# A change to a kernel

A Trainium2 kernel in raw Bass. Each change is traced through the code before it is run; then its result is given, and at the end why.

## The inputs

The reference program's inputs, by name, type and shape:

~~~text
x: float32 [50000, 256]
src: int32 [12500]
dst: int32 [12500]
edge_attr_256: float32 [12500, 256]
edge_weight: float32 [12500]
L0_gnn_W: float32 [2, 256, 256]
L0_gnn_bias: float32 [256]
L1_gnn_W: float32 [256, 8, 32]
L1_gnn_att_src: float32 [8, 32]
L1_gnn_att_dst: float32 [8, 32]
L1_gnn_bias: float32 [256]
L2_gnn_W1: float32 [256, 256]
L2_gnn_b1: float32 [256]
L2_gnn_W2: float32 [256, 256]
L2_gnn_b2: float32 [256]
L3_gnn_w_loop: float32 [256, 256]
L3_gnn_w_in: float32 [256, 256]
L3_gnn_loop_rel: float32 [1, 256]
L3_gnn_w_bias: float32 [256]
L3_gnn_bn_gamma: float32 [256]
L3_gnn_bn_beta: float32 [256]
~~~

## The kernel

This version passes the check below. Parts that the changes do not touch are left out, as marked.

~~~python
from contextlib import ExitStack
import concourse.bass as bass
import numpy as np
from concourse import mybir
from concourse.alu_op_type import AluOpType as ALU
P = 128
N = 50000
E = 12500
D = 256
H = D // P
HEADS = 8
TILES = 4
GROUP = TILES * P
# ... lines 14 to 16 left out
EDGE_PAD = EDGE_GROUPS * GROUP
# ... lines 18 to 33 left out
    def __init__(self, turn, offset, span=RING):
        self.turn, self.offset, self.span = turn, offset, span
        self.parity = offset % 2
    def times(self, per, plus=0):
        return self.turn * (self.span * per) + (self.offset * per + plus)
    def back(self, k):
        if isinstance(self.turn, int) and self.offset < k:
            return None
        return Step(self.turn, self.offset - k, self.span)
class Signal:
    def __init__(self, nc, ctx, name, per, ring):
        self.per, self.ring = per, ring
        self.sems = [ctx.enter_context(nc.semaphore(f"{name}_{i}")) for i in range(ring)]
        self.base = [0] * ring
    def sem(self, step):
        return self.sems[step.offset % self.ring]
    def at(self, step):
        i = step.offset % self.ring
        return self.sems[i], step.turn * (self.per * step.span // self.ring) + (
            self.base[i] + self.per * (step.offset // self.ring + 1))
# ... lines 54 to 56 left out
def pipeline(eng, n, stages, span=RING):
# ... lines 58 to 61 left out
        for lag, stage in stages:
# ... lines 63 to 72 left out
def gnn_kernel(nc, x, src, dst, edge_attr, edge_weight, w_hops, bias0, w_gat, att_src, att_dst, bias1,
               w1_t, b1, w2_t, b2, w_loop, w_in, loop_rel, w_bias, bn_gamma, bn_beta,
               identity, to_freq, attr_to_freq, from_freq_t, head_rows, out):
    def dram(name, shape, dt=F32):
        return nc.dram_tensor(name, shape, dt).ap()
# ... lines 78 to 97 left out
    g_edge_columns = dram("g_edge_columns", (EDGE_GROUPS, P, H * GROUP))
    score_dst = dram("score_dst", (HEADS, EDGE_PAD))
    score_src = dram("score_src", (HEADS, EDGE_PAD))
    score_max = dram("score_max", (HEADS, EDGE_PAD))
# ... lines 102 to 107 stand in the diff
    g_node_columns = dram("g_node_columns", (NODE_GROUPS, P, H * GROUP))
# ... lines 109 to 112 left out
        at = (NODE_GROUPS - 1) * GROUP
# ... lines 114 to 119 left out
    with ctx:
# ... lines 121 to 126 left out
        def link(eng, ins):
            count["chain"] += 1
            ins.then_inc(chain, 1)
            eng.wait_ge(chain, count["chain"])
        def move(eng, *pairs):
            for to, of in pairs:
                eng.dma_start(to, of).then_inc(loads, 16)
                count["loads"] += 16
            eng.wait_ge(loads, count["loads"])
        def tensors(stack):
            count["phase"] += 1
            phase = count["phase"]
            def sb(name, shape, dt=F32):
                return stack.enter_context(nc.sbuf_tensor(f"{name}_p{phase}", shape, dt))
            return sb
        sb = tensors(ctx)
        psum_a = ctx.enter_context(nc.psum_tensor("psum_a", [P, H, GROUP], F32))
        psum_b = ctx.enter_context(nc.psum_tensor("psum_b", [P, H, GROUP], F32))
        psum_c = ctx.enter_context(nc.psum_tensor("psum_c", [P, H, GROUP], F32))
        psum_d = ctx.enter_context(nc.psum_tensor("psum_d", [P, H, GROUP], F32))
# ... lines 147 to 159 left out
        w_hop1 = sb("w_hop1", [P, H, D])
# ... lines 161 to 167 stand in the diff
        w_self = sb("w_self", [P, H, D])
# ... lines 169 to 180 left out
        with ExitStack() as own:
# ... lines 182 to 203 left out
            attr_to = sb("attr_to", [P, H, 3 * P])
            b_row = sb("b_row", [1, 2, D])
            b_rest = sb("b_rest", [1, D])
            b_cut = sb("b_cut", [1, 3, D], BF16)
# ... lines 208 to 213 stand in the diff
            degree = sb("degree", [1, EDGE_PAD])
# ... lines 215 to 217 left out
            attr_f = [sb(f"attr_f{i}", [P, 3, GROUP]) for i in range(2)]
            full = E // P
            rest = E - full * P
# ... lines 221 to 237 left out
                def _(pool):
                    pool.iota(slot_col[:], [[P, EDGE_TILES]], base=0, channel_multiplier=1)
            with nc.Block() as block:
                @block.sync
                def _(sp):
# ... lines 243 to 245 left out
                    move(sp, (ident[:], identity),
# ... lines 247 to 255 left out
                         (rel_twice[:, 0:D], loop_rel), (rel_twice[:, D:2 * D], loop_rel),
# ... lines 257 to 263 stand in the diff
                @block.scalar
                def _(act):
                    with nc.allow_non_contiguous_dma(reason="one value per partition"):
                        for to, of in ((bias1_col, bias1), (wbias_col, w_bias), (gamma_col, bn_gamma), (beta_col, bn_beta)):
                            act.dma_start(to[:], of.rearrange("o (k p) -> p (o k)", p=P)).then_inc(chain, 16)
                            count["chain"] += 16
                    act.wait_ge(chain, count["chain"])
            with nc.Block() as block:
                @block.sync
                def _(sp):
                    move(sp, (slot_of_node[N:NODE_PAD].rearrange("(o q) i -> o (q i)", o=1), zero_i[:]),
                         *((circ[:, k, :], bass.AP(rel_twice.tensor, k * P, [[1, P], [1, D]])) for k in range(H)))
                @block.vector
                def _(dve):
# ... lines 278 to 285 left out
                    dve.tensor_scalar(reset_back_b[:], next_b[:], FAR, -FAR, ALU.mult, ALU.add)
                    dve.tensor_scalar(limit_b[:], next_b[:], -2 * FAR, FAR, ALU.mult, ALU.add)
                    link(dve, dve.scalar_tensor_tensor(last_f[:], next_b[:], float(NO_NODE), dst_f[:], ALU.mult, ALU.add))
                    for att, v in ((att_s, gat_vs), (att_d, gat_vd)):
# ... lines 290 to 295 stand in the diff
                    for cut in range(3):
                        link(dve, dve.tensor_copy(b_cut[:, cut, :], b_rest[:]))
                        link(dve, dve.tensor_copy(b_wide[:], b_cut[:, cut, :]))
                        link(dve, dve.tensor_tensor(b_rest[:], b_rest[:], b_wide[:], ALU.subtract))
# ... lines 300 to 315 left out
                def _(sp):
                    move(sp, *((flags.rearrange("o (t p) -> (o t) p", p=P), rows[:]) for flags, rows in (
                             (same_flags, same_b), (next_flags, next_b), (reset_flags, reset_b),
                             (reset_back_flags, reset_back_b), (limit_flags, limit_b))),
                         (row_cuts.rearrange("(o c) d -> o c d", o=1), b_cut[:]))
# ... lines 321 to 331 left out
                def _(sp):
                    move(sp, (same[:], same_flags.to_broadcast([P, EDGE_PAD])), (reset_back[:], reset_back_flags),
                         (bias_cuts[:, 0:D], row_cuts), (bias_cuts[:, D:2 * D], row_cuts))
# ... lines 335 to 353 left out
            with nc.Block() as block:
# ... lines 355 to 403 left out
                def _(pe):
                    def turn_attr(st):
# ... lines 406 to 411 left out
# ... lines 412 to 422 stand in the diff
                @block.scalar
                def _(act):
                    def columns_out(st):
# ... lines 426 to 428 left out
                        act.activation(attr_c[st.parity][:], psum_a[:], ACT.Copy).then_inc(attr_out.sem(st), 1)
                    def freq_out(st):
# ... lines 431 to 438 stand in the diff
                @block.sync
                def _(sp):
                    move(sp, (norm_row.rearrange("(o t) p -> o (t p)", o=1), degree[:]))
                    move(sp, (norm_t[:], norm_row))
            with nc.Block() as block:
                @block.scalar
                def _(act):
                    link(act, act.activation(norm_t[:], norm_t[:], ACT.Sqrt))
            with nc.Block() as block:
                @block.vector
                def _(dve):
                    link(dve, dve.tensor_scalar(norm_t[:], norm_t[:], 1.0, None, ALU.max))
                    link(dve, dve.reciprocal(norm_t[:], norm_t[:]))
            with nc.Block() as block:
                @block.tensor
                def _(pe):
                    link(pe, pe.transpose(psum_a[:, 0, 0:EDGE_TILES], norm_t[:], ident[0:EDGE_TILES, 0:EDGE_TILES]))
            with nc.Block() as block:
                @block.vector
                def _(dve):
                    link(dve, dve.tensor_copy(norm_col[:], psum_a[:, 0, 0:EDGE_TILES]))
            with nc.Block() as block:
                @block.vector
                def _(dve):
                    link(dve, dve.memset(src_slot[:], NO_SLOT))
                @block.sync
                def _(sp):
                    move(sp, (node_slot[:].rearrange("p (g j) -> p g j", j=TILES),
                              slot_of_node.rearrange("(g p j) o -> p g (j o)", p=P, j=TILES)))
            with nc.Block() as block:
                @block.vector
                def _(dve):
                    link(dve, dve.tensor_copy(node_slot_f[:], node_slot[:]))
                    link(dve, dve.tensor_scalar(lone[:], node_slot_f[:], float(NO_SLOT), None, ALU.is_equal))
        class Norm:
            def __init__(self, sb, name, rows, rows_ready, psum, taken, scale=None, weight=None):
# ... lines 475 to 488 left out
                self.inv_done = signal(f"{name}_scaled_inv_done", 3) if scale else signal(f"{name}_inv_done", 2)
                self.h_done = signal(f"{name}_h_done")
# ... lines 491 to 530 stand in the diff
                if st.back(2):
                    dve.wait_ge(*self.turned.at(st.back(2)))
                rows = self.rows[st.offset % len(self.rows)]
# ... lines 534 to 537 left out
            def normalise_relu(self, act, st):
                b = st.parity
                act.wait_ge(*self.inv_done.at(st))
# ... lines 541 to 546 left out
            def weigh(self, dve, st):
# ... lines 548 to 553 left out
            def turn(self, pe, st):
# ... lines 555 to 558 left out
                for k in range(H):
# ... lines 560 to 565 stand in the diff
                    last = pe.matmul(to[:, j // 2, (j % 2) * D:(j % 2 + 1) * D], columns[:, k, j * P:(j + 1) * P],
# ... lines 567 to 583 left out
        class Tail:
# ... lines 585 to 598 left out
            def slope(self, act, st):
# ... lines 600 to 603 left out
                act.activation(self.leaky[b][:], pair_rows(psum_b), ACT.Copy, scale=SLOPE).then_inc(self.slope_done.sem(st), 1)
            def leak(self, dve, st):
                b = st.parity
                dve.wait_ge(*self.slope_done.at(st))
                dve.tensor_tensor(self.leaky[b][:], pair_rows(psum_b), self.leaky[b][:], ALU.max).then_inc(self.leaky_done.sem(st), 1)
            def square_up(self, act, st):
                b = st.parity
                act.wait_ge(*self.leaky_done.at(st))
                sem, value = self.length_done.at(st)
                for j in range(TILES):
                    last = act.activation(self.square[b][:, j, :], self.leaky[b][:, j, :], ACT.Square, accum_out=self.total[b][:, j:j + 1])
# ... lines 615 to 629 stand in the diff
                if self.base_ready:
# ... lines 631 to 638 left out
        with ExitStack() as own:
# ... lines 640 to 670 left out
            with nc.Block() as block:
# ... lines 672 to 731 left out
                def _(act):
# ... lines 733 to 737 left out
                    def g_out(st):
# ... lines 739 to 742 left out
                        act.activation(gc[st.parity][:], psum_d[:], ACT.Copy).then_inc(gc_done.sem(st), 1)
                    def h3_out(st):
                        act.wait_ge(*norm3.turned.at(st))
                        if st.back(2):
                            act.wait_ge(*g_done.at(st.back(2)))
                        act.activation(h3c[st.parity][:], psum_c[:], ACT.Relu).then_inc(h3c_done.sem(st), 1)
                    def shorten(st):
                        b = st.parity
                        act.wait_ge(*tail.inv_done.at(st))
                        for j in range(TILES):
                            last = act.activation(tail.leaky[b][:, j, :], tail.leaky[b][:, j, :], ACT.Copy,
                                                  scale=tail.inv[b][:, j:j + 1])
                        last.then_inc(scaled.sem(st), 1)
                    pipeline(act, n, [(9, g_out), (8, h3_out), (5, shorten),
                                      (2, lambda st: norm2.deviation(act, st)),
                                      (3, h2_out),
                                      (4, lambda st: tail.slope(act, st)),
                                      (6, lambda st: norm3.deviation(act, st)),
                                      (4, lambda st: tail.square_up(act, st))])
                @block.vector
                def _(dve):
                    def stats(st):
                        dve.wait_ge(*gc_done.at(st))
                        for k in range(H):
                            last = dve.bn_stats(node_stats[:, k, bass.ds(st.times(6), 6)], gc[st.parity][:, k, :])
                        last.then_inc(g_stats.sem(st), 1)
# ... lines 769 to 782 stand in the diff
                @block.tensor
                def _(pe):
                    def product(st):
                        pe.wait_ge(*h2c_done.at(st))
                        if st.back(1):
                            pe.wait_ge(*tail.leaky_done.at(st.back(1)))
                        for half in range(2):
                            pe.matmul(psum_b[:, half, :], ones_cuts[:], bias_cuts[:], start=True, stop=False, skip_group_check=True)
                        rows_product(pe, psum_b, h2c[st.parity], w1, start=False).then_inc(y_done.sem(st), 1)
# ... lines 792 to 878 left out
        two = range(2)
        with ExitStack() as own:
# ... lines 881 to 890 left out
            norm = Norm(sb, "norm", None, None, psum_a, None, weight=tile_weight)
# ... lines 892 to 900 left out
            with nc.Block() as block:
# ... lines 902 to 913 left out
                def _(act):
                    def back(st):
                        act.wait_ge(*back_turned.at(st))
                        if st.back(2):
                            act.wait_ge(*hop_stored.at(st.back(2)))
                        act.activation(rows_back[st.parity][:], pair_rows(psum_c), ACT.Copy).then_inc(back_done.sem(st), 1)
                    pipeline(act, n, [(2, lambda st: norm.normalise_relu(act, st)), (5, back), (1, lambda st: norm.deviation(act, st))])
                @block.vector
                def _(dve):
                    def add_up(st):
# ... lines 924 to 928 left out
                        dve.tensor_tensor(part[b][:], pair_rows(psum_b), dst_rows.rows[st.offset % RING][:], ALU.add).then_inc(added_up.sem(st), 1)
# ... lines 930 to 937 stand in the diff
                        pe.wait_ge(*sums.done.at(st))
# ... lines 939 to 941 left out
                        turn_back(pe, psum_c, sums.columns[st.parity]).then_inc(back_turned.sem(st), 1)
                        rows_product(pe, psum_b, sums.columns[st.parity], w_hop0).then_inc(product_done.sem(st), 1)
# ... lines 944 to 961 left out
        with ExitStack() as own:
# ... lines 963 to 984 left out
                def _(sp):
                    move(sp, (limit[:], limit_flags.to_broadcast([HEADS, EDGE_PAD])))
            with nc.Block() as block:
                @block.gpsimd
                def _(pool):
                    pipeline(pool, n, [(0, lambda st: hop_rows.fetch(pool, st))])
# ... lines 991 to 1000 left out
                def _(dve):
                    def weigh(st):
# ... lines 1003 to 1009 left out
                    def add_up(st):
# ... lines 1011 to 1016 left out
                        dve.tensor_tensor(x1[b][:], pair_rows(psum_b), part[b][:], ALU.add).then_inc(x1_done.sem(st), 1)
                    def out_score(st):
                        dve.wait_ge(*score_done.at(st))
                        if st.back(2):
# ... lines 1021 to 1028 stand in the diff
                        pe.wait_ge(*weighted.at(st))
                        if st.back(1):
                            pe.wait_ge(*sums.done.at(st.back(1)))
# ... lines 1032 to 1035 left out
                    def product(st):
                        pe.wait_ge(*sums.done.at(st))
# ... lines 1038 to 1064 left out
        with ExitStack() as own:
# ... lines 1066 to 1084 left out
                def _(sp):
                    move(sp, (reset[:], reset_flags.to_broadcast([HEADS, EDGE_PAD])))
            with nc.Block() as block:
                @block.gpsimd
                def _(pool):
                    pipeline(pool, n, [(1, lambda st: src_rows.overlay(pool, st))])
                @block.scalar
                def _(act):
# ... lines 1093 to 1097 left out
                    def out_score(st):
# ... lines 1099 to 1106 left out
                def _(dve):
                    def out_gat(st):
# ... lines 1109 to 1111 left out
                        dve.tensor_copy(gat[st.parity][:], psum_b[:]).then_inc(gat_out.sem(st), 1)
                    def highest_so_far(st):
# ... lines 1114 to 1118 left out
                            dve.wait_ge(*highest_done.at(st.back(1)))
# ... lines 1120 to 1126 stand in the diff
                        pe.wait_ge(*h1c_done.at(st))
# ... lines 1128 to 1132 left out
                        columns_product(pe, psum_b, gat_w, h1c[st.parity]).then_inc(gat_done.sem(st), 1)
                    pipeline(pe, n, [(4, lambda st: norm.turn(pe, st)), (5, product)])
                @block.sync
                def _(sp):
# ... lines 1137 to 1142 left out
                    def store_highest(st):
                        sp.wait_ge(*highest_done.at(st))
                        sp.dma_start(score_max[:, bass.ds(st.times(GROUP), GROUP)], highest[st.parity][:]).then_inc(highest_stored.sem(st), 16)
# ... lines 1146 to 1150 left out
        with ExitStack() as own:
            sb = tensors(own)
            cuts = P // HEADS
# ... lines 1154 to 1159 stand in the diff
                @block.sync
                def _(sp):
                    move(sp, (both[0:HEADS, :], score_max), (both[HEADS:2 * HEADS, :], score_dst),
                         (reset_back[:], reset_back_flags.to_broadcast([2 * HEADS, EDGE_PAD])))
            with nc.Block() as block:
                @block.vector
                def _(dve):
                    link(dve, dve.tensor_tensor_scan(both[:, ::-1], reset_back[:, ::-1], both[:, ::-1], -FAR, ALU.add, ALU.max))
            with nc.Block() as block:
                @block.sync
                def _(sp):
                    move(sp, (spread_rows, both[:]))
                    move(sp, (e[:], in_cuts(score_src)), (high[:], in_cuts(spread_rows[0:HEADS])),
                         (gain[:], in_cuts(spread_rows[HEADS:2 * HEADS])))
            with nc.Block() as block:
                @block.vector
                def _(dve):
                    dve.tensor_tensor(e[:], e[:], gain[:], ALU.add)
                    link(dve, dve.tensor_tensor(high[:], high[:], gain[:], ALU.add))
                    dve.scalar_tensor_tensor(e[:], e[:], SLOPE, e[:], ALU.mult, ALU.max)
                    link(dve, dve.scalar_tensor_tensor(high[:], high[:], SLOPE, high[:], ALU.mult, ALU.max))
                    link(dve, dve.tensor_tensor(e[:], e[:], high[:], ALU.subtract))
            with nc.Block() as block:
                @block.scalar
                def _(act):
                    link(act, act.activation(e[:], e[:], ACT.Exp))
            with nc.Block() as block:
                @block.sync
# ... lines 1188 to 1194 stand in the diff
            with nc.Block() as block:
                @block.sync
                def _(sp):
                    move(sp, (inv_rows, both[0:HEADS, :]))
                    move(sp, (e[:], in_cuts(inv_rows)))
            with nc.Block() as block:
                @block.vector
# ... lines 1202 to 1211 stand in the diff
            exps_landed = signal("exps_landed", 16, ring=2)
            invs_landed = signal("invs_landed", 16, ring=2)
# ... lines 1214 to 1221 left out
            x2e_stored = signal("x2e_stored", 16, ring=2)
# ... lines 1223 to 1230 stand in the diff
            x2e = [sb(f"x2e{i}", [P, TILES, D]) for i in two]
            h2c = [sb(f"h2c{i}", [P, H, GROUP]) for i in two]
            sums = Sums(sb, "gat", message, message_done, [divided])
            norm = Norm(sb, "norm", x2e, x2e_done, psum_d, h2c_done)
            with nc.Block() as block:
                @block.scalar
                def _(act):
                    def relu(st):
                        i = st.parity
                        act.wait_ge(*divided.at(st))
                        sem, value = relu_done.at(st)
# ... lines 1242 to 1244 left out
                    def h2_out(st):
                        act.wait_ge(*norm.turned.at(st))
                        if st.back(2):
                            act.wait_ge(*h2c_stored.at(st.back(2)))
                        act.activation(h2c[st.parity][:], psum_d[:], ACT.Copy).then_inc(h2c_done.sem(st), 1)
                    pipeline(act, n, [(5, lambda st: norm.normalise_relu(act, st)), (6, h2_out),
                                      (4, lambda st: norm.deviation(act, st)), (2, relu)])
                @block.vector
                def _(dve):
                    def weigh(st):
                        i = st.parity
                        dve.wait_ge(*gat_landed.at(st))
                        dve.wait_ge(*exps_spread.at(st))
                        dve.tensor_tensor(message[i][:], gat[i][:], psum_a[:], ALU.mult).then_inc(message_done.sem(st), 1)
                    def divide(st):
                        i = st.parity
                        dve.wait_ge(*sums.done.at(st))
# ... lines 1262 to 1264 left out
                        dve.tensor_tensor(ratio[i][:], sums.columns[i][:], psum_b[:], ALU.mult).then_inc(divided.sem(st), 1)
                    def add_up(st):
# ... lines 1267 to 1269 left out
                        if st.back(2):
# ... lines 1271 to 1278 stand in the diff
                        pe.wait_ge(*landed.at(st))
# ... lines 1280 to 1283 left out
                        last.then_inc(done.sem(st), 1)
                    def back(st):
                        pe.wait_ge(*relu_done.at(st))
                        if st.back(1):
                            pe.wait_ge(*x2e_done.at(st.back(1)))
                        turn_back(pe, psum_c, ratio[st.parity]).then_inc(back_turned.sem(st), 1)
# ... lines 1290 to 1293 left out
                def _(sp):
                    def load(st):
# ... lines 1296 to 1307 stand in the diff
                            sp.wait_ge(*x2e_done.at(st.back(2)))
                        sp.dma_start(part[i][:], edge_groups(x1_rows)[st.times(1)]).then_inc(part_landed.sem(st), 16)
# ... lines 1310 to 1321 left out
        with ExitStack() as own:
# ... lines 1323 to 1337 left out
            norm = Norm(sb, "norm", None, None, psum_a, None, weight=tile_weight)
# ... lines 1339 to 1342 left out
            norm3 = Norm(sb, "norm3", None, None, psum_c, h3c_done)
            tail = Tail(sb, y_done, part, part_landed, [x3_stored, x3_sent, norm3.h_done])
            norm3.rows, norm3.rows_ready = tail.x3, tail.x3_done
            with nc.Block() as block:
# ... lines 1347 to 1363 left out
                def _(act):
                    def h3_out(st):
                        act.wait_ge(*norm3.turned.at(st))
                        if st.back(2):
                            act.wait_ge(*h3c_stored.at(st.back(2)))
                        act.activation(h3c[st.parity][:], psum_c[:], ACT.Copy).then_inc(h3c_done.sem(st), 1)
                    pipeline(act, n, [(6, lambda st: tail.slope(act, st)), (9, h3_out),
                                      (3, lambda st: norm.normalise_relu(act, st)), (6, lambda st: tail.square_up(act, st)),
                                      (2, lambda st: norm.deviation(act, st)), (8, lambda st: norm3.normalise_relu(act, st)),
                                      (7, lambda st: norm3.deviation(act, st))])
                @block.vector
                def _(dve):
                    def interact(st):
                        i = st.parity
                        dve.wait_ge(*sums.done.at(st))
                        dve.wait_ge(*h2c_landed.at(st))
                        if st.back(2):
# ... lines 1381 to 1391 stand in the diff
                        pe.wait_ge(*side_done.at(st))
                        if st.back(1):
                            pe.wait_ge(*tail.leaky_done.at(st.back(1)))
# ... lines 1395 to 1397 left out
                        rows_product(pe, psum_b, side[st.parity], w2, start=False).then_inc(y_done.sem(st), 1)
# ... lines 1399 to 1422 left out
        with ExitStack() as own:
# ... lines 1424 to 1449 left out
                def _(sp):
                    move(sp, (nxt[:], next_flags.to_broadcast([P, EDGE_PAD])))
            with nc.Block() as block:
# ... lines 1453 to 1473 left out
                def _(dve):
                    def multiply(st):
# ... lines 1476 to 1482 left out
                    def mask(st):
# ... lines 1484 to 1491 left out
                    def stats(st):
                        i = st.parity
                        dve.wait_ge(*g_masked.at(st))
# ... lines 1495 to 1502 stand in the diff
                    def transform(st):
# ... lines 1504 to 1506 left out
                        columns_product(pe, psum_c, freq, hsc[st.parity]).then_inc(freq_done.sem(st), 1)
                    def from_freq(st):
                        i = st.parity
                        pe.wait_ge(*sums.done.at(st))
# ... lines 1511 to 1557 left out
                def _(act):
                    link(act, act.activation(var[:], var[:], ACT.Sqrt, bias=eps_bn[:]))
# ... lines 1560 to 1608 left out
                    def _(pe):
                        def back(st):
                            pe.wait_ge(*tanh_done.at(st))
                            if st.back(2):
                                pe.wait_ge(*out_done.at(st.back(2)))
                            turn_back(pe, psums[st.parity], act_c[st.parity]).then_inc(out_turned.sem(st), 1)
                        pipeline(pe, n, [(1, back)])
# ... lines 1616 to 1660 left out
def constants():
# ... lines 1662 to 1669 left out
    attr_to_freq = np.concatenate([cos, -sin, real]).T
    by_sum = 2 * cos / D
    by_sum[0] /= 2
# ... lines 1673 to 1679 stand in the diff
    from concourse.bass_utils import run_bass_kernel_spmd
    a = {k: np.asarray(v) for k, v in inputs.items()}
# ... lines 1682 to 1693 left out
    for name, value in arrays.items():
        value = np.ascontiguousarray(value)
# ... lines 1696 to 1701 left out
~~~

## The check

Each version is built for the chip and then run in the instruction-level simulator with its race detector on. The run must end, and the outputs must be finite and agree with the reference within bounds. A version can fail by a data race, a semaphore race, a deadlock, NaN or inf, wrong values, a read of memory that it has not written, or a refusal by the build. The simulator fills memory that was never written with NaN and refuses most reads of bytes that still belong to an earlier tile.

## Change 1, to the kernel above

~~~diff
--- before.py
+++ after.py
@@ -102,6 +102,8 @@
     spread_rows = dram("spread_rows", (2 * HEADS, EDGE_PAD))
     exp_rows = dram("exp_rows", (HEADS, EDGE_PAD))
     inv_rows = dram("inv_rows", (HEADS, EDGE_PAD))
+    exp_cuts = dram("exp_cuts", (3 * HEADS, EDGE_PAD), BF16)
+    inv_cuts = dram("inv_cuts", (3 * HEADS, EDGE_PAD), BF16)
     norm_row = dram("norm_row", (EDGE_TILES, P))
     attr_freq = dram("attr_freq", (EDGE_GROUPS, P, 3 * GROUP))
     x3_nodes = dram("x3_nodes", (N, D))
@@ -161,7 +163,7 @@
         gat_w = sb("gat_w", [P, H, D])
         gat_vs = sb("gat_vs", [P, H, HEADS])
         gat_vd = sb("gat_vd", [P, H, HEADS])
-        head_sel = sb("head_sel", [HEADS, D])
+        head_sel = sb("head_sel", [3 * HEADS, D], BF16)
         w1 = sb("w1", [P, H, D])
         w2 = sb("w2", [P, H, D])
         w_back = sb("w_back", [P, H, D])
@@ -208,6 +210,7 @@
             b_wide = sb("b_wide", [1, D])
             ones_row = sb("ones_row", [1, P])
             bias1_row = sb("bias1_row", [P, D])
+            head_wide = sb("head_wide", [3 * HEADS, D])
             pieces = 5
             ones_wide = sb("ones_wide", [1, EDGE_PAD // pieces], BF16)
             reset_back = sb("reset_back", [1, EDGE_PAD], BF16)
@@ -257,7 +260,7 @@
                          *((to[:], of.rearrange("(k p) n -> p k n", p=P)) for to, of in (
                              (w_hop0, w_hops[0]), (w_hop1, w_hops[1]), (gat_w, w_gat), (w1, w1_t), (w2, w2_t),
                              (freq, to_freq), (loop_w, w_loop), (in_w, w_in), (back_t, from_freq_t), (attr_to, attr_to_freq))),
-                         (head_sel[:], head_rows),
+                         (head_wide[:], head_rows),
                          (b_row[:, 0, :], b1), (b_row[:, 1, :], b2),
                          *((to[:], of.to_broadcast([P, D])) for to, of in (
                              (att_s, att_src), (att_d, att_dst), (bias0_row, bias0), (bias1_row, bias1))))
@@ -290,6 +293,7 @@
                         for k in range(H):
                             link(dve, dve.tensor_tensor(prod[:], gat_w[:, k, :], att[:], ALU.mult))
                             link(dve, dve.tensor_reduce(v[:, k, :], prod[:].rearrange("p (h d) -> p h d", h=HEADS), AX_X, ALU.add))
+                    dve.tensor_copy(head_sel[:], head_wide[:])
                     link(dve, dve.tensor_scalar(prod[:], bias1_row[:], 0.0, None, ALU.max))
                     link(dve, dve.tensor_tensor(lone_row[:], prod[:], bias0_row[:], ALU.add))
                     link(dve, dve.tensor_tensor(b_rest[:], b_row[:, 0, :], b_row[:, 1, :], ALU.add))
@@ -412,11 +416,11 @@
                         last.then_inc(attr_turned.sem(st), 1)
                     def transform(st):
                         pe.wait_ge(*attr_out.at(st))
-                        if st.back(1):
-                            pe.wait_ge(*attr_freq_out.at(st.back(1)))
+                        if st.back(2):
+                            pe.wait_ge(*attr_freq_out.at(st.back(2)))
                         for part in range(3):
                             for k in range(H):
-                                last = pe.matmul((psum_b if part < 2 else psum_c)[:, part % 2, :], attr_to[:, k, part * P:(part + 1) * P],
+                                last = pe.matmul((psum_b, psum_d)[st.parity][:, part, :] if part < 2 else psum_c[:, st.parity, :], attr_to[:, k, part * P:(part + 1) * P],
                                                  attr_c[st.parity][:, k, :], start=k == 0, stop=k == H - 1)
                         last.then_inc(attr_transformed.sem(st), 1)
                     pipeline(pe, EDGE_GROUPS, [(1, turn_attr), (2, transform)])
@@ -431,8 +435,8 @@
                         act.wait_ge(*attr_transformed.at(st))
                         if st.back(2):
                             act.wait_ge(*attr_stored.at(st.back(2)))
-                        act.activation(attr_f[st.parity][:, 0:2, :], psum_b[:], ACT.Copy)
-                        act.activation(attr_f[st.parity][:, 2, :], psum_c[:, 0, :], ACT.Copy).then_inc(attr_freq_out.sem(st), 1)
+                        act.activation(attr_f[st.parity][:, 0:2, :], (psum_b, psum_d)[st.parity][:], ACT.Copy)
+                        act.activation(attr_f[st.parity][:, 2, :], psum_c[:, st.parity, :], ACT.Copy).then_inc(attr_freq_out.sem(st), 1)
                     pipeline(act, EDGE_GROUPS, [(3, freq_out), (1, columns_out)])
             close(EDGE_GROUPS)
             with nc.Block() as block:
@@ -491,40 +495,54 @@
                 if weight:
                     self.weighted = signal(f"{name}_weighted")
                 self.turned = signal(f"{name}_turned")
-            def moments_of(self, dve, st):
-                b = st.parity
+            def halves(self, dve, st):
                 dve.wait_ge(*self.rows_ready.at(st))
                 for j in range(TILES):
-                    last = dve.bn_stats(self.stats[b][:, j, :], self.rows[st.offset % len(self.rows)][:, j, :])
+                    last = dve.bn_stats(self.stats[st.parity][:, j, :], self.rows[st.offset % len(self.rows)][:, j, :])
+                last.then_inc(self.pair_done.sem(st), 1)
+            def add_halves(self, dve, st):
+                b = st.parity
                 sem, value = self.pair_done.at(st)
-                last.then_inc(sem, 1)
+                even, odd = self.stats[b][:, :, 0:3], self.stats[b][:, :, 3:6]
                 dve.wait_ge(sem, value - 2)
-                even, odd = self.stats[b][:, :, 0:3], self.stats[b][:, :, 3:6]
                 dve.tensor_tensor(self.apart[b][:], even[:, :, 1], odd[:, :, 1], ALU.subtract)
                 dve.tensor_tensor(self.mean2[b][:], even[:, :, 1], odd[:, :, 1], ALU.add)
                 dve.tensor_tensor(self.var[b][:], even[:, :, 2], odd[:, :, 2], ALU.add).then_inc(sem, 1)
+            def square_apart(self, dve, st):
+                b = st.parity
+                sem, value = self.pair_done.at(st)
                 dve.wait_ge(sem, value - 1)
                 dve.scalar_tensor_tensor(self.apart[b][:], self.apart[b][:], D / 4.0, self.apart[b][:], ALU.mult, ALU.mult)\
                    .then_inc(sem, 1)
-                dve.wait_ge(sem, value)
+            def variance(self, dve, st):
+                b = st.parity
+                dve.wait_ge(*self.pair_done.at(st))
                 dve.tensor_tensor(self.var[b][:], self.var[b][:], self.apart[b][:], ALU.add).then_inc(self.moments_done.sem(st), 1)
+            def moments(self, dve, lag):
+                return [(lag, lambda st, step=step: step(dve, st))
+                        for step in (self.halves, self.add_halves, self.square_apart, self.variance)]
             def deviation(self, act, st):
                 b = st.parity
                 act.wait_ge(*self.moments_done.at(st))
                 act.activation(self.dev[b][:], self.var[b][:], ACT.Sqrt, bias=eps_ln[:], scale=1.0 / D).then_inc(self.dev_done.sem(st), 1)
-            def inverse(self, dve, st):
-                b, done = st.parity, self.inv_done
-                sem, value = done.at(st)
+            def invert(self, dve, st):
+                b = st.parity
                 dve.wait_ge(*self.dev_done.at(st))
                 if st.back(2):
                     dve.wait_ge(*self.h_done.at(st.back(2)))
-                dve.reciprocal(self.inv[b][:], self.dev[b][:]).then_inc(sem, 1)
-                dve.wait_ge(sem, value - done.per + 1)
-                if self.scale:
-                    dve.tensor_tensor(self.inv[b][:], self.inv[b][:], self.scale(st), ALU.mult).then_inc(sem, 1)
-                    dve.wait_ge(sem, value - 1)
+                dve.reciprocal(self.inv[b][:], self.dev[b][:]).then_inc(self.inv_done.sem(st), 1)
+            def scale_inverse(self, dve, st):
+                b, (sem, value) = st.parity, self.inv_done.at(st)
+                dve.wait_ge(sem, value - 2)
+                dve.tensor_tensor(self.inv[b][:], self.inv[b][:], self.scale(st), ALU.mult).then_inc(sem, 1)
+            def offset(self, dve, st):
+                b, (sem, value) = st.parity, self.inv_done.at(st)
+                dve.wait_ge(sem, value - 1)
                 dve.scalar_tensor_tensor(self.off[b][:], self.mean2[b][:], -0.5, self.inv[b][:], ALU.mult, ALU.mult)\
                    .then_inc(sem, 1)
+            def inverse(self, dve, lag):
+                steps = (self.invert, self.scale_inverse, self.offset) if self.scale else (self.invert, self.offset)
+                return [(lag, lambda st, step=step: step(dve, st)) for step in steps]
             def normalise(self, dve, st):
                 b = st.parity
                 dve.wait_ge(*self.inv_done.at(st))
@@ -560,6 +578,11 @@
                     for j in range(TILES):
                         last = pe.transpose(self.psum[:, k, j * P:(j + 1) * P], self.h[b][:, j, k * P:(k + 1) * P], ident[:])
                 last.then_inc(self.turned.sem(st), 1)
+        def woven(a, b):
+            out = []
+            for i in range(max(len(a), len(b))):
+                out += a[i:i + 1] + b[i:i + 1]
+            return out
         def rows_product(pe, to, columns, weights, start=True, stop=True):
             for j in range(TILES):
                 for k in range(H):
@@ -615,15 +638,18 @@
                 last.then_inc(sem, 1)
                 act.wait_ge(sem, value - 1)
                 act.activation(self.length[b][:], self.total[b][:], ACT.Sqrt).then_inc(sem, 1)
-            def inverse(self, dve, st):
+            def bound_length(self, dve, st):
                 b = st.parity
                 dve.wait_ge(*self.length_done.at(st))
-                sem, value = self.inv_done.at(st)
                 if st.back(2):
                     dve.wait_ge(*self.x3_done.at(st.back(2)))
-                dve.tensor_scalar(self.inv[b][:], self.length[b][:], 1e-12, None, ALU.max).then_inc(sem, 1)
+                dve.tensor_scalar(self.inv[b][:], self.length[b][:], 1e-12, None, ALU.max).then_inc(self.inv_done.sem(st), 1)
+            def invert(self, dve, st):
+                b, (sem, value) = st.parity, self.inv_done.at(st)
                 dve.wait_ge(sem, value - 1)
                 dve.reciprocal(self.inv[b][:], self.inv[b][:]).then_inc(sem, 1)
+            def inverse(self, dve, lag):
+                return [(lag, lambda st: self.bound_length(dve, st)), (lag, lambda st: self.invert(dve, st))]
             def residual(self, dve, st):
                 b = st.parity
                 dve.wait_ge(*self.inv_done.at(st))
@@ -769,14 +795,11 @@
                     def keep_slots(st):
                         dve.wait_ge(*edges_fetched.at(st))
                         dve.tensor_copy(src_slot[:, bass.ds(st.times(1), 1)], slot_of[st.offset % RING][:]).then_inc(slot_kept.sem(st), 1)
-                    pipeline(dve, n, [(5, lambda st: tail.inverse(dve, st)),
-                                      (2, lambda st: norm2.moments_of(dve, st)),
-                                      (6, lambda st: norm3.moments_of(dve, st)),
+                    pipeline(dve, n, [*woven(tail.inverse(dve, 5), woven(norm2.inverse(dve, 3), norm3.inverse(dve, 7))),
+                                      (3, lambda st: norm2.normalise(dve, st)),
+                                      (7, lambda st: norm3.normalise(dve, st)),
                                       (4, lambda st: tail.leak(dve, st)),
-                                      (2, lambda st: norm2.inverse(dve, st)),
-                                      (2, lambda st: norm2.normalise(dve, st)),
-                                      (6, lambda st: norm3.inverse(dve, st)),
-                                      (6, lambda st: norm3.normalise(dve, st)),
+                                      *woven(norm2.moments(dve, 2), norm3.moments(dve, 6)),
                                       (9, stats), (2, keep_slots)])
                     dve.wait_ge(*g_stats.at(Step(0, n - 1)))
                     dve.wait_ge(*slot_kept.at(Step(0, n - 1)))
@@ -930,8 +953,9 @@
                         dve.wait_ge(*added_up.at(st))
                         dve.tensor_tensor(part[b][:], part[b][:], bias0_row[:].unsqueeze(1).to_broadcast([P, TILES, D]), ALU.add)\
                            .then_inc(part_done.sem(st), 1)
-                    pipeline(dve, n, [(5, add_up), (3, lambda st: sums.scan(dve, st)), (1, lambda st: norm.moments_of(dve, st)),
-                                      (2, lambda st: norm.weigh(dve, st)), (1, lambda st: norm.inverse(dve, st))])
+                    pipeline(dve, n, [*norm.inverse(dve, 2),
+                                      *woven(norm.moments(dve, 1), [(5, add_up), (3, lambda st: sums.scan(dve, st)),
+                                                                    (2, lambda st: norm.weigh(dve, st))])])
                 @block.tensor
                 def _(pe):
                     def product(st):
@@ -1021,8 +1045,8 @@
                             dve.wait_ge(*score_stored.at(st.back(2)))
                         dve.tensor_tensor(score[st.parity][:], psum_d[0:HEADS, 0, :], limit[:, bass.ds(st.times(GROUP), GROUP)], ALU.min)\
                            .then_inc(score_out.sem(st), 1)
-                    pipeline(dve, n, [(8, out_score), (4, add_up), (4, lambda st: norm.moments_of(dve, st)), (2, lambda st: sums.scan(dve, st)),
-                                      (1, weigh), (4, lambda st: norm.inverse(dve, st))])
+                    pipeline(dve, n, [(8, out_score), *norm.inverse(dve, 5), (4, add_up),
+                                      *woven(norm.moments(dve, 4), [(2, lambda st: sums.scan(dve, st)), (1, weigh)])])
                 @block.tensor
                 def _(pe):
                     def turn(st):
@@ -1120,7 +1144,7 @@
                         dve.tensor_tensor_scan(highest[b][:], reset[:, bass.ds(st.times(GROUP), GROUP)], score[b][:],
                                                highest[1 - b][:, GROUP - 1:GROUP] if st.back(1) else -FAR, ALU.add, ALU.max)\
                            .then_inc(highest_done.sem(st), 1)
-                    pipeline(dve, n, [(7, highest_so_far), (6, out_gat), (2, lambda st: norm.moments_of(dve, st)), (2, lambda st: norm.inverse(dve, st))])
+                    pipeline(dve, n, [*norm.inverse(dve, 3), *woven(norm.moments(dve, 2), [(6, out_gat), (7, highest_so_far)])])
                 @block.tensor
                 def _(pe):
                     def product(st):
@@ -1154,6 +1178,15 @@
             both = sb("softmax_both", [2 * HEADS, EDGE_PAD])
             reset_back = sb("softmax_reset", [2 * HEADS, EDGE_PAD], BF16)
             e, high, gain = (sb(f"softmax_{name}", [P, EDGE_PAD // cuts]) for name in ("e", "high", "gain"))
+            cut_up = [sb(f"softmax_cut{i}", [P, EDGE_PAD // cuts], BF16) for i in range(3)]
+            def split(dve):
+                link(dve, dve.tensor_copy(cut_up[0][:], e[:]))
+                rest = e
+                for i in range(2):
+                    link(dve, dve.tensor_copy(high[:], cut_up[i][:]))
+                    link(dve, dve.tensor_tensor(gain[:], rest[:], high[:], ALU.subtract))
+                    link(dve, dve.tensor_copy(cut_up[i + 1][:], gain[:]))
+                    rest = gain
             def in_cuts(rows):
                 return rows.rearrange("h (c i) -> (h c) i", c=cuts)
             with nc.Block() as block:
@@ -1188,7 +1221,13 @@
                 def _(sp):
                     move(sp, (in_cuts(exp_rows), e[:]))
                     move(sp, (both[0:HEADS, :], exp_rows))
-            with nc.Block() as block:
+                @block.vector
+                def _(dve):
+                    split(dve)
+            with nc.Block() as block:
+                @block.sync
+                def _(sp):
+                    move(sp, *((in_cuts(exp_cuts[i * HEADS:(i + 1) * HEADS]), cut_up[i][:]) for i in range(3)))
                 @block.vector
                 def _(dve):
                     link(dve, dve.tensor_tensor_scan(both[0:HEADS, :], same[0:HEADS, :], both[0:HEADS, :], 0.0, ALU.mult, ALU.add))
@@ -1202,10 +1241,11 @@
                 def _(dve):
                     link(dve, dve.tensor_scalar(e[:], e[:], 1e-16, None, ALU.add))
                     link(dve, dve.reciprocal(e[:], e[:]))
-            with nc.Block() as block:
-                @block.sync
-                def _(sp):
-                    move(sp, (in_cuts(inv_rows), e[:]))
+                    split(dve)
+            with nc.Block() as block:
+                @block.sync
+                def _(sp):
+                    move(sp, *((in_cuts(inv_cuts[i * HEADS:(i + 1) * HEADS]), cut_up[i][:]) for i in range(3)))
         with ExitStack() as own:
             sb = tensors(own)
             gat_landed = signal("gat_landed", 16, ring=2)
@@ -1223,8 +1263,8 @@
             h2c_done = signal("h2c_done")
             h2c_stored = signal("h2c_stored", 16, ring=2)
             gat = [sb(f"gat{i}", [P, H, GROUP]) for i in two]
-            exps = [sb(f"exps{i}", [HEADS, GROUP]) for i in two]
-            invs = [sb(f"invs{i}", [HEADS, GROUP]) for i in two]
+            exps = [sb(f"exps{i}", [3 * HEADS, GROUP], BF16) for i in two]
+            invs = [sb(f"invs{i}", [3 * HEADS, GROUP], BF16) for i in two]
             message = [sb(f"message{i}", [P, H, GROUP]) for i in two]
             ratio = [sb(f"ratio{i}", [P, H, GROUP]) for i in two]
             part = [sb(f"part{i}", [P, TILES, D]) for i in two]
@@ -1271,8 +1311,8 @@
                             dve.wait_ge(*x2e_stored.at(st.back(2)))
                             dve.wait_ge(*norm.h_done.at(st.back(2)))
                         dve.tensor_tensor(x2e[i][:], pair_rows(psum_c), part[i][:], ALU.add).then_inc(x2e_done.sem(st), 1)
-                    pipeline(dve, n, [(4, add_up), (4, lambda st: norm.moments_of(dve, st)), (2, divide),
-                                      (1, weigh), (1, lambda st: sums.scan(dve, st)), (4, lambda st: norm.inverse(dve, st))])
+                    pipeline(dve, n, [*norm.inverse(dve, 5), (4, add_up),
+                                      *woven(norm.moments(dve, 4), [(2, divide), (1, weigh), (1, lambda st: sums.scan(dve, st))])])
                 @block.tensor
                 def _(pe):
                     def spread_heads(psum, rows, landed, used_up, done, st):
@@ -1296,12 +1336,12 @@
                         i = st.parity
                         if st.back(2):
                             sp.wait_ge(*message_done.at(st.back(2)))
-                        sp.dma_start(exps[i][:], exp_rows[:, bass.ds(st.times(GROUP), GROUP)]).then_inc(exps_landed.sem(st), 16)
+                        sp.dma_start(exps[i][:], exp_cuts[:, bass.ds(st.times(GROUP), GROUP)]).then_inc(exps_landed.sem(st), 16)
                         sp.dma_start(gat[i][:].rearrange("p k n -> p (k n)"), gat_columns[st.times(1)]).then_inc(gat_landed.sem(st), 16)
                     def load_inv(st):
                         if st.back(2):
                             sp.wait_ge(*invs_spread.at(st.back(2)))
-                        sp.dma_start(invs[st.parity][:], inv_rows[:, bass.ds(st.times(GROUP), GROUP)]).then_inc(invs_landed.sem(st), 16)
+                        sp.dma_start(invs[st.parity][:], inv_cuts[:, bass.ds(st.times(GROUP), GROUP)]).then_inc(invs_landed.sem(st), 16)
                     def load_x1(st):
                         i = st.parity
                         if st.back(2):
@@ -1381,11 +1421,12 @@
                             dve.wait_ge(*y_done.at(st.back(2)))
                         dve.scalar_tensor_tensor(side[i][:], h2c[st.offset % RING][:], 1.0, sums.columns[i][:], ALU.add, ALU.mult)\
                            .then_inc(side_done.sem(st), 1)
-                    pipeline(dve, n, [(7, lambda st: tail.inverse(dve, st)), (6, lambda st: tail.leak(dve, st)),
-                                      (7, lambda st: tail.residual(dve, st)), (7, lambda st: norm3.moments_of(dve, st)),
+                    pipeline(dve, n, [*woven(norm.inverse(dve, 3), woven(norm3.inverse(dve, 8), tail.inverse(dve, 7))),
+                                      (6, lambda st: tail.leak(dve, st)),
+                                      (7, lambda st: tail.residual(dve, st)),
                                       (4, lambda st: sums.scan(dve, st)), (4, interact),
-                                      (2, lambda st: norm.moments_of(dve, st)), (3, lambda st: norm.weigh(dve, st)),
-                                      (7, lambda st: norm3.inverse(dve, st)), (2, lambda st: norm.inverse(dve, st))])
+                                      (3, lambda st: norm.weigh(dve, st)),
+                                      *woven(norm3.moments(dve, 7), norm.moments(dve, 2))])
                 @block.tensor
                 def _(pe):
                     def product(st):
@@ -1495,8 +1536,8 @@
                         for k in range(H):
                             last = dve.bn_stats(node_stats[:, k, bass.ds(st.times(6, 6 * NODE_GROUPS), 6)], ge[i][:, k, :])
                         last.then_inc(g_counted.sem(st), 1)
-                    pipeline(dve, n, [(9, mask), (5, multiply), (7, lambda st: sums.scan(dve, st)),
-                                      (1, lambda st: norm.moments_of(dve, st)), (9, stats), (1, lambda st: norm.inverse(dve, st))])
+                    pipeline(dve, n, [*norm.inverse(dve, 2), (9, mask), (5, multiply),
+                                      *woven(norm.moments(dve, 1), [(7, lambda st: sums.scan(dve, st)), (9, stats)])])
                     dve.wait_ge(*g_counted.at(Step(0, n - 1)))
                 @block.tensor
                 def _(pe):
@@ -1673,7 +1714,7 @@
     by_difference = -2 * sin / D
     by_difference[0] = nyquist / D
     from_freq = np.concatenate([by_sum, by_difference])
-    heads = np.repeat(np.eye(HEADS), D // HEADS, axis=1)
+    heads = np.tile(np.repeat(np.eye(HEADS), D // HEADS, axis=1), (3, 1))
     return {"identity": np.eye(P), "to_freq": to_freq, "attr_to_freq": attr_to_freq, "from_freq_t": from_freq.T, "head_rows": heads}
 def kernel(**inputs):
     from concourse import bacc
~~~

### Trace

**Step 1: the diff, in order.**
- DRAM: `exp_cuts` and `inv_cuts`, (24, EDGE_PAD) BF16.
- `head_sel` goes from [8, 256] F32 to [24, 256] BF16. `head_wide` [24, 256] F32 is new, loaded from `head_rows` and cast by an unlinked `dve.tensor_copy`.
- Attribute phase: `transform` alternates `psum_b`/`psum_d` and the halves of `psum_c`, waiting on `back(2)` instead of `back(1)`. `freq_out` follows.
- `Norm`: `moments_of` becomes four stages and `inverse` two or three. `woven` interleaves lists.
- `Tail`: `inverse` becomes two stages.
- First node block, DVE list: inverses first (lags 5, 3, 7), normalise at 3 and 7, `leak` at 4, then moments at 2 and 6.
- Hop blocks, score block, GAT block, x2 block, side block, last block: DVE lists reordered, norm inverses one lag later.
- Softmax: `cut_up` x3, `split`, moves into the cut tensors.
- `exps`/`invs` become [24, 512] BF16, loaded from the cuts.
- `constants`: heads tiled three times.

**Step 2: attribute phase banks.** GROUP is 512, so each [:, k, :] slice is 2048 bytes, one bank, and each PSUM tensor has two. For st=0, `transform` writes both banks of `psum_b` and bank 0 of `psum_c`; for st=1, both of `psum_d` and bank 1 of `psum_c`; st=2 returns to `psum_b` after `attr_freq_out` of st=0. Could the first `freq_out` activation still be reading then? The increment is on the second activation, and ScalarE is strict FIFO, so the increment follows the first. `psum_a` remains the transpose target. The reuse wait for `attr_c` is in left-out lines, and its buffers do not change.

**Step 3: head selection.** `head_wide` is filled by `move`, which waits for its full count, in an earlier block. The cast precedes linked DVE instructions in its block, and `head_sel` is first needed far later. Row i*8+h of the tiled matrix selects head h. `exp_cuts[i * HEADS:(i + 1) * HEADS]` holds piece i of head h at the same row. Indices agree, and K is 24 on both operands, each BF16.

**Step 4: softmax split.** `cut_up[0]` = bf16(e); `high` widens it; `gain` = e - high; `cut_up[1]` = bf16(gain); `high` widens that; `gain` is reduced in place; `cut_up[2]` is the remainder. Each instruction is linked. In the first block the DMA reads `e` while DVE reads `e`: two reads. The DMA writes `both`, which `split` does not touch. The next block moves `cut_up` out while the scan works on `both`. The `inv` split rewrites `cut_up` only after that move has waited on `loads`. DVE uses `chain` and SP uses `loads`, so the semaphores are separate. Types match on the SP DMAs, so no cast is asked of HWDGE.

**Step 5: semaphore arithmetic in Norm.** For one step `pair_done` gains 1 in `halves`, 1 in `add_halves` (wait value-2), 1 in `square_apart` (wait value-1), and `variance` waits for value. That is 3 per step, as before. `inv_done`: without scale, per 2, `invert` +1 and `offset` waits value-1; with scale, per 3, `scale_inverse` waits value-2 and `offset` value-1. Both add up.

**Step 6: reuse with the later inverse.** Can `add_halves(s+2)` overwrite `var[b]` before ScalarE has read it in `deviation(s)`? With moments at lag L, `invert(s)` runs in trip s+L+1 and waits `dev_done(s)`; `add_halves(s+2)` runs in trip s+L+2. Covered by `dve.wait_ge(*self.dev_done.at(st))`. `dev[b]`: `deviation(s+2)` waits for `variance(s+2)`, which follows `invert(s)` on DVE. Ordered as well.

**Step 7: first node block, engine orders.** The pipeline body is partly left out; `for lag, stage in stages:` shows that stages are taken in list order, a stage of lag L handling step t-L in trip t.

ScalarE, printed and untouched, per trip t: `g_out(t-9)`, `h3_out(t-8)`, `shorten(t-5)`, `norm2.deviation(t-2)`, `h2_out(t-3)`, `tail.slope(t-4)`, `norm3.deviation(t-6)`, `square_up(t-4)`.

DVE before the change: `tail.inverse(t-5)`, `norm2.moments_of(t-2)`, `norm3.moments_of(t-6)`, `tail.leak(t-4)`, and so on. After: the inverses, `normalise` (t-3, t-7), `tail.leak(t-4)`, and only then `norm2.moments(t-2)` woven with norm3.

Does DVE reach `leak` and wait for something behind a ScalarE wait on those moments?

Trips 0 and 1: nothing of these. Trip 2: DVE runs `moments(0)`, ScalarE `deviation(0)`. Trip 3: DVE runs `invert(0)`, `offset(0)`, `normalise(0)`, `moments(1)`; ScalarE runs `deviation(1)`, then `h2_out(0)`. There is no `leak` or `slope` yet, so both engines pass.

Trip 4, DVE: norm2 inverse and normalise of step 1 (`dev_done(1)` came in ScalarE trip 3), then `leak(0)`: `dve.wait_ge(*self.slope_done.at(st))`. The only increment of `slope_done` for step 0 is on the activation in `tail.slope(0)`.

Trip 4, ScalarE: first `norm2.deviation(2)`: `act.wait_ge(*self.moments_done.at(st))`. That increment is on `variance(2)`, DVE trip 4, behind `leak(0)`. `slope(0)` stands two stages after `deviation(2)` on ScalarE.

The cycle: DVE `leak(0)` waits for ScalarE `slope(0)`, which is behind `deviation(2)`, which waits for DVE `variance(2)`, which is behind `leak(0)`. Could `moments_done` for step 2 be met by an earlier increment? `at` gives a value including step 2's own increment, whatever the ring. Could an engine pass over a waiting instruction? ScalarE and VectorE are strict FIFO, so neither passes it. In the old list `moments_of(2)` came before `leak(0)`, which broke this cycle. No printed hunk touches the ScalarE list. Step 2 exists for any real n here.

**Step 8: remaining blocks.** Side block: ScalarE has `slope` (6) first and the deviations (2, 7) after it, so `leak` before moments closes there. Hop block: `normalise_relu(t-2)` needs `inverse(t-2)`, now first on DVE, and that needs `deviation(t-2)` from trip t-1: no cycle. x2 block: `add_up(t-4)` needs `relu(t-4)` from trip t-2, and the inverse at lag 5 matches `normalise_relu` at lag 5. The other lists depend on left-out lines.

**Step 9: weighing.** Bank alternation, BF16 pieces and count arithmetic close. The cycle in trip 4 of the first node block is independent of timing and comes before the hop, softmax and GAT phases. The forecast is a deadlock between VectorE and ScalarE. The remaining doubt is the unseen pipeline body.

Verdict before the run: it deadlocks (chance of passing: 4 in 100).

### Result

The version deadlocked.

~~~text
DeadlockException: Deadlock detected!
simulate(): machine quiescent with 30 timeline(s) still parked — deadlock:
  core 0 I-1179: parked on SemWait { wait: SyncWait { sync_type: semaphore, id: 117, ant_name: Some("x2_done_0"), wait_mode: sem_ge_imm, wait_value: Some(5), wait_reg: None }, receive_overhead_ns: 0 }
  core 0 I-1560: parked on SemWait { wait: SyncWait { sync_type: semaphore, id: 145, ant_name: Some("scaled_0"), wait_mode: sem_ge_imm, wait_value: Some(1), wait_reg: None }, receive_overhead_ns: 35 }
  core 0 I-1935: parked on SemWait { wait: SyncWait { sync_type: semaphore, id: 129, ant_name: Some("norm_moments_done_0"), wait_mode: sem_ge_imm, wait_value: Some(3), wait_reg: None }, receive_overhead_ns: 8 }
[cut]
~~~

## Trying a fix

Step 7 of the trace found it. `norm_moments_done_0` at 3 fits `deviation(2)` on ScalarE; `scaled_0` at 1 fits a waiter on `shorten(0)`, one trip behind it. `x2_done_0` at 5 likely waits behind that. The message is cut, and the ring and unseen waiters are inferred. Moments must precede `leak` again.

~~~diff
--- before.py
+++ after.py
@@ -799,6 +799,6 @@
                                       (3, lambda st: norm2.normalise(dve, st)),
                                       (7, lambda st: norm3.normalise(dve, st)),
+                                      *woven(norm2.moments(dve, 2), norm3.moments(dve, 6)),
                                       (4, lambda st: tail.leak(dve, st)),
-                                      *woven(norm2.moments(dve, 2), norm3.moments(dve, 6)),
                                       (9, stats), (2, keep_slots)])
                     dve.wait_ge(*g_stats.at(Step(0, n - 1)))
~~~

`variance(2)` now precedes `leak(0)` on VectorE, so ScalarE can pass `deviation(2)` and reach `slope(0)`. The woven order and later inverses stay, and no count or allocation changes. The printed lists of the other blocks show no such cycle. What remains is the risk in left-out lines: the TensorE and GpSimd lists of this block, whose lags now meet later normalise stages, and reuse waits in later phases that the deadlock hid. Chance of passing: 82 in 100.

The patched version passed the check.

The run confirms that `leak` behind both moments lists ends the deadlock; the patched version was not run on a chip. The patch cures the fault and gives up the new place of `leak` ahead of the moments. "Moments must precede `leak` again" is too wide: with the printed ScalarE list, the moments of `norm2` suffice. The printed part of the message does not show VectorE's wait on `slope_done`; that half of the cycle rests on the printed lists and on the patch that passed. The ring and the unseen waiters were inferred and stay unproven. The printed lists show another place to break this cycle: `tail.slope` ahead of `norm2.deviation` on ScalarE, which would leave `leak` where the change put it. Waits in left-out lines could still stand against it.

## Why change 1 failed

The deciding rule comes from the code's list order and from the Trainium skill's page on PSUM, which calls the ScalarE and VectorE queues strict FIFO: a wait at the head of one holds back everything queued behind it. In the passing kernel `norm2.moments_of` stood before `tail.leak`, and that protected these lines. The same waits would hang a chip (not run).

The trace in hindsight. Step 7 decided it and holds: "DVE `leak(0)` waits for ScalarE `slope(0)`, which is behind `deviation(2)`". It rested on the unseen `pipeline` body, and the result supports its reading that stages run in list order. Step 8 left open the lists with unprinted waits; the failing run gave no verdict on them, and the patched version ran them to the end. It keeps the bank alternation, BF16 cuts and split stages of steps 2 to 6, so those closures stand in the simulator.

To carry over. When stages of a software pipeline are reordered on one in-order engine, write one full trip of each engine's list side by side. Follow each wait to the instruction that signals it, and on through the waits queued ahead of that instruction, and check that no such chain comes back to where it began. A wait on something queued behind another engine's wait is harmless as long as the chain does not close. Here the moved `moments` had to be compared with a ScalarE list that the diff did not touch.
